# A change to a kernel

A Trainium2 kernel in raw Bass for eight cores. Each change is traced through the code before it is run; then its result is given, and at the end why.

## The inputs

The reference program's inputs, by name, type and shape, before any split over the cores:

~~~text
L0_attn_x: float32 [4, 2048, 2048]
L0_attn_Wq: float32 [2048, 1024]
L0_attn_Wk: float32 [2048, 1024]
L0_attn_Wkg1: float32 [2048, 16]
L0_attn_Wkg2: float32 [16, 1024]
L0_attn_bkg2: float32 [1024]
L0_attn_Wv: float32 [2048, 2048]
L0_attn_Wg: float32 [2048, 2048]
L0_attn_bg: float32 [2048]
L0_attn_Wo: float32 [2048, 2048]
L0_ffn_w_gate: float32 [8192, 2048]
L0_ffn_w_up: float32 [8192, 2048]
L0_ffn_w_down: float32 [2048, 8192]
~~~

## The kernel

This version passes the check below. Parts that the changes do not touch are left out, as marked.

~~~python
import contextlib
import numpy as np
import concourse.bass as bass
import concourse.mybir as mybir
from concourse.bass_utils import run_bass_kernel_spmd
F32 = mybir.dt.float32
BF16 = mybir.dt.bfloat16
FP16 = mybir.dt.float16
FP8 = mybir.dt.float8e4
I8T = mybir.dt.int8
AF = mybir.ActivationFunctionType
OP = mybir.AluOpType
AX = mybir.AxisListType
D = 2048
H = 8
DV = 256
CH = 128
TOK = 1024
NCH = TOK // CH
GA = 512
CPG = GA // CH
NG = TOK // GA
I8 = 8192
EPS = 1e-5
# ... lines 25 to 32 left out
def tile_cols(w, m=128):
    di, no = w.shape
# ... lines 35 to 45 stand in the diff
    def __call__(self, instr, sem=None):
        sem = self.sem if sem is None else sem
        self.n[sem.name] = self.n.get(sem.name, 0) + 1
        self.last = (sem, self.n[sem.name])
        instr.then_inc(sem, 1)
        return self.last
    def wait(self):
        if self.last:
            self.h.wait_ge(*self.last)
    def need(self, tok):
        if tok and self.met.get(tok[0].name, 0) < tok[1]:
            self.met[tok[0].name] = tok[1]
# ... lines 58 to 137 stand in the diff
            ns[e.slot] += 1
            e.nstore = ns[e.slot]
        if e.of is not None:
            nl[e.slot] += 1
# ... lines 142 to 159 stand in the diff
        free = sorted(free, key=lambda x: (x < nq, x)) if rot < nq else free
# ... lines 161 to 177 left out
        self.b_hb, self.b_fw, self.b_ab, self.b_mx, self.b_bc, self.b_q = base
# ... lines 179 to 199 left out
        self.t_col = t + 1
        self.t_bc = t + 2
# ... lines 202 to 204 left out
        while len(self.t_qc) < nq:
# ... lines 206 to 209 left out
            while len(self.t_qc) < len(self.t_q) and ab > 0 and self.t_q[len(self.t_qc)] <= t:
                self.t_qc.append(t)
                ab -= 2.0
# ... lines 213 to 230 stand in the diff
        us = [("v", d, c)] + ([("s", d, 0), ("s", d, 1)] if c == 1 else []) if d < 4 else []
        for u in us + ([("g", d - 1, c)] if d else []):
# ... lines 233 to 242 left out
def pj(g, j):
    return 15 - j if g else j
def build():
    nc = bass.Bass("TRN2", target_bir_lowering=False)
    din = lambda name, shape: nc.dram_tensor(name, shape, F32, kind="ExternalInput").ap()
    x_own = din("x_own", [TOK, D])
# ... lines 249 to 268 left out
    RA = lambda name, shape, dt: top.enter_context(nc.sbuf_tensor(name, shape, dt))
    SEM = lambda name: top.enter_context(nc.semaphore(name))
# ... lines 271 to 273 left out
    s_col = RA("s_col", [128, 4], F32)
    is_col = RA("is_col", [128, 4], F32)
    s127 = RA("s127", [128, 4], F32)
    sred = RA("sred", [128, 4], F32)
    scol = RA("scol", [128, 128], F32)
    mvx = RA("mvx", [128, 2, 2], F32)
    rstdx = RA("rstdx", [128, 2], F32)
    rstdo = RA("rstdo", [128, 2 * NCH], F32)
# ... lines 282 to 287 stand in the diff
    gcol = RA("gcol", [128, CPG], F32)
    deq8 = [RA(f"deq8_{g}", [128, CPG], F32) for g in range(2)]
    hpm_t, idh_t = hi_t[:, 0:256], hi_t[:, 256:384]
    idf_t, ones_t, bg_c = cf_t[:, 0:128], cf_t[:, 128:256], cf_t[:, 256:272]
# ... lines 292 to 296 left out
    KB = 1024
    O_X, O_R, O_P0, O_K, O_Q0, O_Q1 = 0, 32 * KB, 64 * KB, 96 * KB, 128 * KB, 144 * KB
    O_W, O_M = 160 * KB, 184 * KB
    assert BASE + O_M + 20 * KB <= nc.sbuf_usable_end
    def AT(name, shape, dt, off):
        return nc.alloc_sbuf_tensor_at(name, shape, dt, offset=BASE + off)
# ... lines 303 to 313 stand in the diff
    Z = AT("Z", [128, H, 16, 128], BF16, O_P0)
# ... lines 315 to 342 left out
    P_T = [AT(f"P_T{g}", [128, 16, 512], BF16, (O_Q0, O_Q1)[g]) for g in range(2)]
    v_p = AT("v_p", [128, NCH, 2 * DV], BF16, O_M)
    ketm = AT("ketm", [128, 2, 2, 2, CH], BF16, O_M + 8 * KB)
    amT = AT("amT", [128, 2, 2, 2, CH], BF16, O_M + 10 * KB)
# ... lines 347 to 355 stand in the diff
    psh = [t[:].bitcast(FP16) for t in ps]
# ... lines 357 to 384 left out
    s_rm, s_re = SEM("proj_mm"), SEM("proj_evacuated")
# ... lines 386 to 389 left out
    s_om, s_oe = SEM("o_mm"), SEM("o_copied")
    s_ov, s_or, s_on = SEM("o_var"), SEM("o_rstd"), SEM("o_normed")
    s_wo = [SEM(f"wo_loaded{b}") for b in range(4)]
# ... lines 393 to 405 stand in the diff
    s_fw, s_ab, s_mx = SEM("butterfly_final"), SEM("abs_done"), SEM("max_taken")
    s_mr, s_mtp = SEM("max_ready"), SEM("max_transposed")
    s_dg, s_bc, s_bcc = SEM("diag_ready"), SEM("bcast_mm"), SEM("bcast_copied")
    s_q8, s_xq = SEM("q_int8"), SEM("q_bf16")
# ... lines 410 to 418 left out
    def wait_slot(h, e):
        if e.i < RING:
            return
        prev = ENTS[e.i - RING]
        if prev.step is not None:
# ... lines 424 to 429 stand in the diff
            return tern_d[i * 128:(i + 1) * 128, :]
# ... lines 431 to 442 left out
    def tensor_program(t):
# ... lines 444 to 644 left out
        for d in range(5):
            e, f = d - 1, d - 2
            for c in range(NCH):
# ... lines 648 to 660 left out
                if e >= 0:
# ... lines 662 to 700 stand in the diff
        def prep_transposes(x, c):
            t.wait_ge(s_xh, x.n * CPG + c + 1)
            if x.n == 0 and c == 0:
                t.wait_ge(s_b4e, n_b4)
                t.wait_ge(s_tu, 7 * H)
                t.wait_ge(s_oe, 4 * NCH)
# ... lines 707 to 715 left out
        def hadamard_quad(x, q):
# ... lines 717 to 722 left out
            for jo in range(4):
# ... lines 724 to 729 left out
                                  rhs=src[:, j * 512:(j + 1) * 512], start=(j == 0), stop=(j == 3))
# ... lines 731 to 739 stand in the diff
            mm.then_inc(s_mtp, 1)
        def broadcast(x, i):
            diag = SLOTS[x.n][x.M if i else x.spare].bitcast(F32)[:, 512:1024]
            t.wait_ge(s_dg, x.b_bc + i + 1)
            if i:
                t.wait_ge(s_bcc, x.b_bc + i)
            t.matmul(out=bank7[:, 0:512], lhsT=ones_t, rhs=diag, start=True,
# ... lines 747 to 755 stand in the diff
                if step == x.t_col:
# ... lines 757 to 761 left out
        def wait_tile(e):
            if e.job is not None:
                t.wait_ge(s_ter, e.job.count)
            else:
                t.wait_ge(s_tl[e.slot], 16 * e.nload)
# ... lines 767 to 777 stand in the diff
        def down(step):
# ... lines 779 to 785 left out
            for tok in range(CPG):
# ... lines 787 to 797 left out
                if k4 == 15:
# ... lines 799 to 814 stand in the diff
        for tile in (t1p[0], t1p[1], t1o):
# ... lines 816 to 842 left out
        def k_decay(n, half):
            w, c = 2 * n + half, x_chunk(n)
            v.wait_ge(s_kp, w + 1)
# ... lines 846 to 851 stand in the diff
        v.wait_ge(s_cst[1], 16 * 2)
# ... lines 853 to 858 left out
        for n in range(8):
            x_norm(n + 2)
            x_stats(n + 3)
# ... lines 862 to 873 stand in the diff
        own(v.memset(rmask[:, :, 0:1], 0.0))
        own.wait()
# ... lines 876 to 1006 left out
        o_norm(3)
# ... lines 1008 to 1063 stand in the diff
        def stats(src, c):
            for i in range(4):
                own(v.bn_stats(out=bst[:, c, 6 * i:6 * i + 6], in_=src[:, i * 512:(i + 1) * 512]))
        def aggregate(c, sem=None):
# ... lines 1068 to 1074 stand in the diff
        def butterfly(x, p):
# ... lines 1076 to 1164 left out
        def final_sum(g, c):
# ... lines 1166 to 1172 left out
            for h in range(2):
                own(v.tensor_tensor(out=out_t[c][h], in0=y_t[g][c][:, h * 1024:(h + 1) * 1024],
# ... lines 1175 to 1188 stand in the diff
                        butterfly(x, p)
# ... lines 1190 to 1200 left out
# ... lines 1201 to 1247 stand in the diff
            if step < NGU:
# ... lines 1249 to 1258 left out
# ... lines 1259 to 1267 stand in the diff
        def sum_some(n):
            for _, j in zip(range(n), sums):
                weight_abs(j)
# ... lines 1271 to 1304 left out
        own(s.activation(out=rstdx[:, 0:1], in_=cst_t[:, 1:2], func=AF.Ln, bias=EPS))
# ... lines 1306 to 1321 left out
        for q in range(32):
# ... lines 1323 to 1326 left out
            s.activation(out=Z[:, 4 * half:4 * half + 4, j, :],
                         in_=ps[q % 4][:, 0:512].rearrange("p (h f) -> p h f", h=4),
# ... lines 1329 to 1335 stand in the diff
# ... lines 1336 to 1356 left out
        for m in range(16):
            h, half = m // 2, m % 2
            s.wait_ge(s_km, m + 1)
            s.activation(out=kq[:, h, 4 * half:4 * half + 4, 0, :],
                         in_=ps[m % 4][:, 0:512].rearrange("p (c f) -> p c f", c=4),
                         func=AF.Copy).then_inc(s_ke, 1)
# ... lines 1363 to 1369 stand in the diff
                gate_own(h + 1)
# ... lines 1371 to 1377 stand in the diff
            s.activation(out=o_h[:, 2 * e:2 * e + 2, c, :],
                         in_=ps[6 + n % 2][:, 0:512].rearrange("p (h f) -> p h f", h=2),
                         func=AF.Copy).then_inc(s_oe, 1)
        def gate_sig(e, n):
            r, h, oc, half = RU[("g", e, n)], 2 * e + n // 4, n // 2 % 2, n % 2
            s.wait_ge(s_rm, r + 1)
# ... lines 1384 to 1393 left out
        for d in range(5):
            e, f = d - 1, d - 2
            for c in range(NCH):
# ... lines 1397 to 1400 left out
                if d == 4 and c == 6:
# ... lines 1402 to 1436 stand in the diff
        def inv_std(sem):
# ... lines 1438 to 1443 stand in the diff
                s.wait_ge(s_hb, u + 1)
                s.activation(out=P2[1][:, 48 + half * 8:56 + half * 8, c * 128:(c + 1) * 128],
                             in_=bank16[u % 3].rearrange("p (j f) -> p j f", j=8),
                             func=AF.Copy).then_inc(s_hbe, 1)
# ... lines 1448 to 1459 left out
        def widen(x, i):
            s.wait_ge(s_q8, x.b_q + i + 1)
# ... lines 1462 to 1473 stand in the diff
        def beside_last(step):
            for x in XF:
# ... lines 1476 to 1478 left out
# ... lines 1479 to 1505 stand in the diff
                if d % 16 == 15:
                    for tok in range(CPG):
                        s.wait_ge(s_dnb, d // 16 * 4 + tok + 1)
                        s.activation(out=y_t[g][tok][:, cb * 512:(cb + 1) * 512],
                                     in_=ps[tok][:, 0:512], func=AF.Copy,
                                     scale=deq8[g][:, tok:tok + 1]).then_inc(s_dev, 1)
# ... lines 1512 to 1517 left out
    def gpsimd_program(p):
# ... lines 1519 to 1566 left out
        p.wait_ge(s_rm, RU[("s", 3, 1)] + 1)
        load_wo(0)
        load_wg(6)
# ... lines 1570 to 1582 stand in the diff
        for j in FJOBS:
            e = j.entry
            if e and e.stored:
                p.wait_ge(s_ter, j.count)
# ... lines 1587 to 1602 left out
    def sync_program(y):
        def load_x(n):
            c = x_chunk(n)
            if n >= 2:
                y.wait_ge(s_lx, n - 1)
            src = x_pre if n < 8 else x_own
# ... lines 1609 to 1618 stand in the diff
        load_x(0)
        y.dma_start(out=bk_tmp[64:65, :], in_=bkg2).then_inc(s_cst[1], 16)
        load_x(1)
# ... lines 1622 to 1635 stand in the diff
                y.wait_ge(s_st[e.of.slot], 16 * e.of.nstore)
                y.dma_start(out=tq[e.slot][:].rearrange("p j c -> p (j c)"), in_=copy_of(e.what)
                            ).then_inc(s_tl[e.slot], 16)
# ... lines 1639 to 1654 left out
    had = hadamard(128) * np.float32(HS)
    after = (jj > ii).astype(np.float32)
    bias = f(inp["L0_attn_bkg2"]).reshape(1, 1024)
# ... lines 1658 to 1708 left out
~~~

## The check

Each version is built for the chip and then run in the instruction-level simulator with its race detector on. The run must end, and the outputs must be finite and agree with the reference within bounds. A version can fail by a data race, a semaphore race, a deadlock, NaN or inf, wrong values, a read of memory that it has not written, or a refusal by the build. The simulator fills memory that was never written with NaN and refuses most reads of bytes that still belong to an earlier tile. The race detector takes semaphore waits and drains, with what follows from them, as order. Queue order serves between TensorE's matmuls and transposes, except in the row-tile case below; on another engine it does not order a compute instruction's write after an earlier compute instruction's read, whatever the distance. It also counts as data races, when nothing orders them, two engines on one PSUM bank and 32-partition quadrant, reads included; two matmuls from different row tiles of one tiling mode into one bank and quadrant; and two Pool instructions in which different Q7 cores both read or both write the same 16 partitions, the cores being counted from each operand's start partition. A wait on an engine's compute instruction covers its earlier compute instructions. Most reads of SBUF or PSUM bytes last written under another tensor's name are refused, padding included.

## Change 1, to the kernel above

~~~diff
--- before.py
+++ after.py
@@ -35,11 +35,10 @@
     t = w.reshape(di // 128, 128, no // m, m).transpose(2, 1, 0, 3)
     return np.ascontiguousarray(t.reshape(no // m * 128, di // 128 * m))
 HS = 0.125
-WO1 = -34
+WO0, WO1 = -32, -16
 NS = 32
-NA = 22
 RING = 6
-NWF = 3
+SUMS_ATT = "av" * 8 + "vav" * 8 + "a" * 56
 class Own:
     def __init__(self, h, sem):
         self.h, self.sem, self.n, self.last, self.met = h, sem, {}, None, {}
@@ -58,80 +57,103 @@
             self.h.wait_ge(*tok)
 def gate_up_order():
     alone, both = list(range(NS)), list(range(NS, 64))
-    items = [(oc, (0,)) for oc in alone[:NA]]
-    rest = alone[NA:]
-    for i, oc in enumerate(both):
-        items.append((oc, (0, 1)))
-        if i < len(rest):
-            items.append((rest[i], (0,)))
-    items += [(oc, (1,)) for oc in alone]
-    return items
-ITEMS = gate_up_order()
-STEPS_GU = [(kind, oc, grps) for oc, grps in ITEMS for kind in "gu"]
+    steps = [("g", oc, (0,)) for oc in alone] + [("g", oc, (0, 1)) for oc in both]
+    for a, b in zip(alone, both):
+        steps += [("u", b, (0, 1)), ("u", a, (0,))]
+    steps.append(("g", 0, (1,)))
+    for oc in alone[1:]:
+        steps += [("g", oc, (1,)), ("u", oc - 1, (1,))]
+    return steps + [("u", NS - 1, (1,))]
+STEPS_GU = gate_up_order()
 NGU = len(STEPS_GU)
 NSTEP = NGU + 128
 def unit_table():
-    table, k, item = [], 0, 0
+    table, k = [], 0
     for kind, oc, grps in STEPS_GU:
-        units = []
-        for i, g in enumerate(grps):
-            units.append((k, g, item + i))
-            k += 1
-        if kind == "u":
-            item += len(grps)
-        table.append(units)
+        table.append([(k + i, g) for i, g in enumerate(grps)])
+        k += len(grps)
     return table, k
 UNITS, NUNIT = unit_table()
-LAST_UNIT = [max(k for us in UNITS for k, g, _ in us if g == gg) for gg in range(2)]
-FIRST_U1 = min(s for s in range(NGU) if STEPS_GU[s][0] == "u" and 1 in STEPS_GU[s][2])
+LAST_UNIT = [max(k for us in UNITS for k, g in us if g == gg) for gg in range(2)]
+FIRST_UP = min(s for s in range(NGU) if STEPS_GU[s][0] == "u")
+FIRST_1 = min(s for s in range(NGU) if 1 in STEPS_GU[s][2])
+FIRST_C = max(s for s in range(NGU) if 0 in STEPS_GU[s][2]) + 1
+T8, T9 = FIRST_C + 1, NGU + 2
 class Entry:
     def __init__(self, i, what, step):
         self.i, self.slot, self.what, self.step = i, i % RING, what, step
         self.job, self.of, self.stored, self.nstore, self.nload = None, None, False, 0, 0
 class Job:
-    def __init__(self, n, what, entry, pos, count, col):
-        self.n, self.slot, self.what, self.entry = n, n % NWF, what, entry
-        self.pos, self.count, self.col = pos, count, col
+    def __init__(self, n, what, entry, pos, eng, count, slot, prev):
+        self.n, self.what, self.entry, self.pos = n, what, entry, pos
+        self.eng, self.count, self.slot, self.prev = eng, count, slot, prev
+        self.nth = prev.nth + 1 if prev else 1
+        self.col = 64 * (what[0] == "u") + what[1]
 def entry_table():
     ents, at_step, jobs, first = [], [], [], {}
-    nsum, nter = 0, 0
-    def add_sum(what):
-        nonlocal nsum
-        nsum += 1
-        jobs.append(Job(len(jobs), what, None, len(ents) - 1, nsum, (nsum - 1) % 128))
-    def add(what, step):
-        nonlocal nter
+    count, last, turn = {"a": 0, "v": 0, "t": 0}, {}, [0]
+    sums = iter([(kind, i) for kind in "gud" for i in range(64)])
+    sums_left = {"g": 64, "u": 64, "d": 64}
+    JOB, COPY = 3.35, 0.84
+    def add_job(what, entry, eng, slots):
+        count[eng] += 1
+        slot = slots[turn[0] % len(slots)]
+        turn[0] += 1
+        jobs.append(Job(len(jobs), what, entry, entry.i if entry else len(ents) - 1, eng, count[eng],
+                        slot, last.get(slot)))
+        last[slot] = jobs[-1]
+    def add_sum(eng, slots):
+        what = next(sums)
+        sums_left[what[0]] -= 1
+        add_job(what, None, eng, slots)
+    def add(what, step, slots):
         e = Entry(len(ents), what, step)
         ents.append(e)
         if what in first:
             e.of = first[what]
             e.of.stored = True
         else:
-            nter += 1
             first[what] = e
-            e.job = Job(len(jobs), what, e, e.i, nter, None)
-            jobs.append(e.job)
+            add_job(what, e, "t", slots)
+            e.job = jobs[-1]
         return e
-    for kind in "gu":
-        for i in range(64):
-            add_sum((kind, i))
-    nd, nsd, once_more = 0, 0, 0
+    for eng in SUMS_ATT:
+        add_sum(eng, (0, 1, 2))
+    pe, dma, nd, sd = 0.0, 0.0, 0, None
     for s, (kind, oc, grps) in enumerate(STEPS_GU):
-        at_step.append(add((kind, oc), s))
-        if kind == "u" and len(grps) == 2:
-            for _ in range(2):
-                add_sum(("d", nsd))
-                nsd += 1
-        if kind == "u" and grps == (1,):
-            once_more += 1
-            if once_more > 2:
-                add(("d", nd), None)
+        slots = (0, 1, 2) if s < 10 or s >= FIRST_C - 2 else (0, 1, 2, 3, 4, 5, 6)
+        new = (kind, oc) not in first
+        at_step.append(add((kind, oc), s, slots))
+        dma = max(dma, pe - 8.0) + (JOB + COPY * (oc < NS) if new else COPY)
+        pe = max(pe, dma - 8.0) + 3.45 * len(grps) + (3.6 if T8 <= s < T8 + 16 else 0.0)
+        n = 0
+        while n < len(grps) and s >= NS - 2:
+            if sums_left["u"] and (dma + JOB <= pe or sums_left["u"] > FIRST_UP - 6 - s):
+                add_sum("a", slots)
+                dma += JOB
+            elif sums_left["d"] and not sums_left["u"] and dma + JOB <= pe:
+                add_sum("a", slots)
+                dma += JOB
+                sd = s
+            elif sd and not sums_left["d"] and s > sd + 3 and dma + JOB + COPY <= pe:
+                add(("d", nd), None, slots)
                 nd += 1
+                dma += JOB + COPY
+            else:
+                break
+            n += 1
     for s in range(128):
-        if s % 3 != 2 and nd < 64:
-            add(("d", nd), None)
+        slots = (0, 1, 2, 7)
+        if s >= nd and s < 64:
+            nd = s + 1
+            dma += JOB
+        at_step.append(add(("d", s % 64), NGU + s, slots))
+        dma = max(dma, pe - 8.0) + COPY
+        pe += 3.9
+        if nd < 64 and dma + JOB + COPY <= pe:
+            add(("d", nd), None, slots)
             nd += 1
-        at_step.append(add(("d", s % 64), NGU + s))
+            dma += JOB + COPY
     ns, nl = [0] * RING, [0] * RING
     for e in ents:
         if e.stored:
@@ -142,18 +164,24 @@
             e.nload = nl[e.slot]
     return ents, at_step, jobs
 ENTS, ENT_AT, JOBS = entry_table()
-NSUM = 128
-SUMS, FJOBS = JOBS[:NSUM], JOBS[NSUM:]
+SUMS, FJOBS = JOBS[:len(SUMS_ATT)], JOBS[len(SUMS_ATT):]
+def sums_done(kind, eng):
+    return max([j.count for j in JOBS if j.entry is None and j.eng == eng and
+                "gud".index(j.what[0]) <= "gud".index(kind)], default=0)
 def upto(step):
     return ENT_AT[min(step + 2, NSTEP - 1)].i + 1
 def jobs_of_step(step):
     lo = upto(step - 1) if step > -1 else 0
     return [j for j in FJOBS if lo <= j.pos < upto(step)]
-STEP_SD = 1 + max(s for s in range(NGU) for j in jobs_of_step(s) if j.entry is None)
-assert min(s for s in range(NSTEP) for j in jobs_of_step(s) if j.what[0] == "d" and j.entry) > STEP_SD + 2
+STEP_SUM = [None] + [1 + max(s for s in range(NGU) for j in jobs_of_step(s)
+                             if j.entry is None and j.what[0] == kind) for kind in "ud"]
+for m in (1, 2):
+    assert min(s for s in range(NSTEP) for j in jobs_of_step(s)
+               if j.what[0] == "gud"[m] and j.entry) > STEP_SUM[m] + 1
 class Transform:
-    def __init__(self, n, nq, rot, t_had, vfree, afree, base):
+    def __init__(self, n, nq, rot, t_had, vfree, afree, base, prep=None):
         self.n, self.nq = n, nq
+        self.t_stats, self.t_xh, self.t_tr = prep or ([], [], [])
         self.had = [t_had + q for q in range(nq)]
         self.out = [nq + q if q < rot else q - rot for q in range(nq)]
         free = [x for x in range(nq + 4) if x not in self.out]
@@ -213,18 +241,23 @@
             t += 1
             vb, ab = vfree(t), afree(t)
         self.t_end = t
-T8 = max(s for s in range(NGU) if 0 in STEPS_GU[s][2]) + 2
-T9 = NGU + 2
 XF = [
-    Transform(0, 4, 4, WO1 + 13, lambda t: 9.0, lambda t: 9.0, (8, 0, 0, 0, 0, 0)),
-    Transform(1, 4, 4, 16, lambda t: 1.7, lambda t: 1.7, (32, 4, 4, 3, 2, 4)),
+    Transform(0, 4, 4, -13, lambda t: 9.0, lambda t: 9.0, (8, 0, 0, 0, 0, 0),
+              ([-22 + 2 * c for c in range(4)], [-21 + 2 * c for c in range(4)],
+               [-20 + 2 * c for c in range(4)])),
+    Transform(1, 4, 4, 4, lambda t: 1.7, lambda t: 1.7, (32, 4, 4, 3, 2, 4),
+              ([-12 + 4 * c for c in range(4)], [1, 1, 2, 2], [2, 2, 3, 3])),
     Transform(2, 16, 2, T8, lambda t: 5.3 if t < T8 + 16 else 2.2, lambda t: 2.0,
               (48, 8, 8, 6, 4, 8)),
     Transform(3, 16, 2, T9, lambda t: 5.3 if t < T9 + 16 else 3.4, lambda t: 2.5,
               (112, 24, 24, 21, 5, 24))]
-STATS_AT = [[WO1 + 2 + c for c in range(4)], [2 * c for c in range(4)]]
-STEP0 = min(XF[0].t_end + 1, 0)
-assert XF[0].t_end <= 0 and XF[1].t_end <= 2 * NA
+assert XF[0].t_end <= 0 and XF[1].t_end < FIRST_1 and STEP_SUM[1] > XF[1].t_bc + 2
+DOWN_FIRST = STEP_SUM[2] + 2 < XF[2].t_col
+assert DOWN_FIRST or XF[2].t_bc + 2 < STEP_SUM[2] and STEP_SUM[2] + 2 < NGU
+def wo_order(G, u):
+    if G:
+        return u % 4, u // 4
+    return (u // 4, u % 4) if u < 8 else (2 + u % 2, (u - 8) // 2)
 RU, B4, n_ru, n_b4 = {}, {}, 0, 0
 for d in range(5):
     for c in range(NCH):
@@ -282,6 +315,9 @@
     bst = RA("bst", [128, CPG, 24], F32)
     mv = RA("mv", [128, CPG, 2], F32)
     rstd = RA("rstd", [128, CPG], F32)
+    bstw = RA("bstw", [128, CPG, 24], F32)
+    mvw = RA("mvw", [128, CPG, 2], F32)
+    rstdw = RA("rstdw", [128, CPG], F32)
     amx = RA("amx", [128, CPG], F32)
     am1 = [RA(f"am1_{g}", [128, CPG], F32) for g in range(2)]
     kcol = RA("kcol", [128, CPG], F32)
@@ -303,11 +339,11 @@
     P2 = [AT("P2_0", [128, 64, 512], FP16, O_P0), AT("P2_1", [128, 64, 512], FP16, O_X)]
     x_res = AT("x_res", [128, NCH, D], BF16, O_X)
     xq = [AT(f"xq{g}", [128, 16, 512], BF16, (O_Q0, O_Q1)[g]) for g in range(2)]
-    wfb = [AT(f"wfb{i}", [128, D], F32, O_W + 8 * KB * i) for i in range(NWF)]
+    wfb = [AT(f"wfb{i}", [128, D], F32, off) for i, off in enumerate(
+        [O_W + 8 * KB * i for i in range(3)] + [O_X + 8 * KB * i for i in range(4)] + [O_M + 8 * KB])]
     tq = [AT(f"tq{i}", [128, 16, 128], FP8, O_M + 2 * KB * ((i - 2) % RING + (4 if i < 2 else 0)))
           for i in range(RING)]
-    g_scr = [AT(f"g_scr{i}", [128, 512], FP16, O_M + (8 + i) * KB) for i in range(2)]
-    sig_scr = [AT(f"sig_scr{i}", [128, 512], FP16, O_M + (10 + i) * KB) for i in range(2)]
+    sig_scr = [AT(f"sig_scr{i}", [128, 512], FP16, O_M + (8 + i) * KB) for i in range(4)]
     bc_g = [AT(f"bc_g{i}", [128, 512], F32, O_M + (12 + 2 * i) * KB) for i in range(2)]
     wk_t = AT("wk_t", [128, 16, 1024], BF16, O_X)
     xT = AT("xT", [128, 16, 1024], BF16, O_R)
@@ -347,9 +383,6 @@
     T_s = [AT(f"T_s{i}", [128, 2, DV], F32, O_M + (12 + 2 * i) * KB) for i in range(2)]
     S_b = [AT(f"S_b{i}", [128, 2, DV], BF16, O_M + (16 + i) * KB) for i in range(2)]
     wo_s = [AT(f"wo_s{b}", [128, 16, 512], BF16, O_P0 + 16 * KB * b) for b in (1, 0, 2, 3)]
-    bstw = AT("bstw", [128, CPG, 24], F32, O_M + 19 * KB)
-    mvw = AT("mvw", [128, CPG, 2], F32, O_M + 19 * KB + 512)
-    rstdw = AT("rstdw", [128, CPG], F32, O_M + 19 * KB + 640)
     a_t = [AT(f"a_t{c}", [128, D], FP16, O_M + 4 * KB * c) for c in range(CPG)]
     ps = [top.enter_context(nc.psum_tensor(f"ps{i}", [128, 512], F32)) for i in range(8)]
     psb = [t[:].bitcast(BF16) for t in ps]
@@ -393,13 +426,14 @@
     s_wm, s_we = SEM("wo_mm"), SEM("wo_evacuated")
     s_xl = [SEM(f"x_res_loaded{g}") for g in range(2)]
     s_av, s_ar, s_x1 = SEM("attn_var"), SEM("attn_rstd"), SEM("x1_ready")
-    s_wab, s_sr, s_sm, s_sc2 = SEM("weight_abs"), SEM("stat_red"), SEM("stat_mm"), SEM("stat_scale")
+    s_wab, s_wav = SEM("weight_abs"), SEM("weight_abs_vector")
+    s_sr, s_sm, s_sc2 = SEM("stat_red"), SEM("stat_mm"), SEM("stat_scale")
     s_x1s, s_x1l = SEM("x1_saved"), SEM("x1_loaded")
-    s_wfl = [SEM(f"wf_loaded{i}") for i in range(NWF)]
+    s_wfl = [SEM(f"wf_loaded{i}") for i in range(8)]
     s_wsc, s_ter = SEM("weight_scaled"), SEM("weight_ternary")
     s_st = [SEM(f"tern_stored{i}") for i in range(RING)]
     s_tl = [SEM(f"tern_loaded{i}") for i in range(RING)]
-    s_gu, s_gue, s_sig = SEM("gu_mm"), SEM("gu_evacuated"), SEM("g_sigmoid")
+    s_gu, s_gue, s_sig, s_sg = SEM("gu_mm"), SEM("gu_evacuated"), SEM("g_sigmoid"), SEM("g_silu")
     s_dn, s_dnb, s_dev = SEM("dn_tile_used"), SEM("dn_bank_done"), SEM("dn_evacuated")
     s_pv, s_pr, s_xh = SEM("prep_var"), SEM("prep_rstd"), SEM("xhat_ready")
     s_hb, s_hbe = SEM("had_bank_done"), SEM("had_bank_evacuated")
@@ -424,6 +458,10 @@
             h.wait_ge(*used(prev.step))
         if prev.stored:
             h.wait_ge(s_st[prev.slot], 16 * prev.nstore)
+    def job_loaded(h, j):
+        h.wait_ge(s_wfl[j.slot], 16 * j.nth)
+    def wait_job(h, j):
+        h.wait_ge({"a": s_wab, "v": s_wav, "t": s_ter}[j.eng], j.count)
     def copy_of(what):
         kind, i = what
         if kind == "d":
@@ -662,39 +700,35 @@
                     if d == 4 and c == 6:
                         chunk(e, 7)
                     gates(e, c)
-        def wo_unit(G, cb, ci, w, js):
-            bank = ci if G == 0 else cb
+        def wo_part(G, u, js):
+            cb, ci = wo_order(G, u)
             for j in js:
-                mm = t.matmul(out=ps[bank][:, 0:512], lhsT=P_T[G][:, pj(G, j), ci * 128:(ci + 1) * 128],
+                mm = t.matmul(out=ps[u % 4][:, 0:512],
+                              lhsT=P_T[G][:, pj(G, j), ci * 128:(ci + 1) * 128],
                               rhs=wo_s[cb][:, j, :], start=(j == 0), stop=(j == 15))
             if js[-1] == 15:
                 mm.then_inc(s_wm, 1)
+        def wo_unit(G, u):
+            if G == 0 and u in (4, 8, 9):
+                t.wait_ge(s_wo[wo_order(G, u)[0]], 16)
+            t.wait_ge(s_we, 16 * G + u - 3)
+            wo_part(G, u, range(16))
         t.wait_ge(s_re, n_ru)
         t.wait_ge(s_amk, 16)
         t.wait_ge(s_b4e, B4[("o", 5, 1)] + 1)
         t.wait_ge(s_wo[0], 16)
         for ci in range(CPG):
-            wo_unit(0, 0, ci, ci, range(12))
+            wo_part(0, ci, range(12))
         for h in (6, 7):
             o_transposes(h, 0)
             o_transposes(h, 1)
         t.wait_ge(s_b4e, n_b4)
         for ci in range(CPG):
-            wo_unit(0, 0, ci, ci, range(12, 16))
-        for cb in range(1, 4):
-            t.wait_ge(s_wo[cb], 16)
-            for ci in range(CPG):
-                w = cb * 4 + ci
-                t.wait_ge(s_we, w - 3)
-                wo_unit(0, cb, ci, w, range(16))
-        def wo_second(w):
-            ci, cb = w // 4, w % 4
-            t.wait_ge(s_we, 16 + w - 3)
-            wo_unit(1, cb, ci, 16 + w, range(16))
-        def weight_sums(n, cols):
+            wo_part(0, ci, range(12, 16))
+        def weight_sums(n):
             t.wait_ge(s_sr, n + 1)
-            t.wait_ge(s_oe, 4 * NCH) if n == 0 else t.wait_ge(s_bcc, 4)
-            t.matmul(out=ps[7][:, 0:cols], lhsT=ones_t, rhs=sred[:, 0:cols], start=True,
+            t.wait_ge(s_oe, 4 * NCH) if n == 0 else t.wait_ge(s_bcc, 4 if n == 1 or DOWN_FIRST else 5)
+            t.matmul(out=ps[7][:, 0:1], lhsT=ones_t, rhs=sred[:, 0:1], start=True,
                      stop=True).then_inc(s_sm, 1)
         bank16 = psh[4:7]
         max16, bank7 = psh[7], ps[7]
@@ -731,9 +765,9 @@
                 mm.then_inc(s_hb, 1)
         def max_transposes(x):
             t.wait_ge(s_mr, x.n + 1)
-            t.wait_ge(s_bcc, x.b_bc) if x.b_bc else t.wait_ge(s_sc2, 1)
-            if x.n == 2:
-                t.wait_ge(s_sc2, 2)
+            if x.b_bc:
+                t.wait_ge(s_bcc, x.b_bc)
+            t.wait_ge(s_sc2, (1, 1, 3 if DOWN_FIRST else 2, 3)[x.n])
             for c in range(CPG):
                 mm = t.transpose(out=max16[:, c * 128:(c + 1) * 128],
                                  in_=SLOTS[x.n][x.M][:, c * 128:(c + 1) * 128], identity=idh_t)
@@ -747,9 +781,8 @@
                      stop=True).then_inc(s_bc, 1)
         def beside(step):
             for x in XF:
-                if x.n < 2:
-                    c = step - (x.had[0] - 5)
-                    if 0 <= c < CPG:
+                for c, at in enumerate(x.t_tr):
+                    if at == step:
                         prep_transposes(x, c)
                 if step in x.had:
                     hadamard_quad(x, step - x.had[0])
@@ -767,11 +800,12 @@
         def gate_up(step):
             e = ENT_AT[step]
             wait_tile(e)
-            for k, g, item in UNITS[step]:
-                t.wait_ge(s_xq, 4 * (g + 1))
+            for k, g in UNITS[step]:
                 if k >= 4:
                     t.wait_ge(s_gue, k - 3)
                 for j in range(16):
+                    if j % 4 == 0 and step in (0, FIRST_1):
+                        t.wait_ge(s_xq, 4 * g + j // 4 + 1)
                     mm = t.matmul(out=ps[k % 4][:, 0:512], lhsT=tq[e.slot][:, j, :],
                                   rhs=xq[g][:, j, :], start=(j == 0), stop=(j == 15))
                 mm.then_inc(s_gu, 1)
@@ -799,16 +833,15 @@
                     mm.then_inc(s_dnb, 1)
             if k4 < 15:
                 mm.then_inc(s_dn, 1)
-        for step in range(WO1, 0):
-            if step == WO1:
-                weight_sums(0, 2)
+        weight_sums(0)
+        for step in range(WO0 + 4, 0):
             beside(step)
-            if step < WO1 + 16:
-                wo_second(step - WO1)
+            wo_unit(step >= WO1, step - (WO1 if step >= WO1 else WO0))
         for step in range(NSTEP):
             beside(step)
-            if step == STEP_SD + 1:
-                weight_sums(1, 1)
+            for n in (1, 2):
+                if step == STEP_SUM[n] + 1:
+                    weight_sums(n)
             gate_up(step) if step < NGU else down(step)
     def vector_program(v):
         own = Own(v, own_v)
@@ -846,6 +879,12 @@
             v.wait_ge(s_dec, w + 1)
             v.tensor_tensor(out=kp[:, c, half * 512:(half + 1) * 512], in0=ps[half][:, 0:512],
                             in1=dec[half][:], op=OP.mult).then_inc(s_kpe, 1)
+        sums = iter([j for j in SUMS if j.eng == "v"])
+        def weight_abs(n):
+            for _, j in zip(range(n), sums):
+                job_loaded(v, j)
+                own(v.tensor_reduce(out=scol[:, j.col:j.col + 1], in_=wfb[j.slot][:], axis=AX.X,
+                                    op=OP.add, apply_absolute_value=True), s_wav)
         x_stats(0)
         x_norm(0)
         v.wait_ge(s_cst[0], 16 * 5)
@@ -862,12 +901,15 @@
             t1_copy(n + 1)
             k_decay(n, 0)
             k_decay(n, 1)
+            weight_abs(1)
         for i in range(7):
             if i + 10 < 16:
                 x_norm(i + 10)
             if i + 11 < 16:
                 x_stats(i + 11)
             t1_copy(9 + i)
+            weight_abs(2)
+        weight_abs(2)
         v.wait_ge(s_lx, 16)
         own(v.memset(rmask[:], 1.0))
         own.wait()
@@ -1008,56 +1050,48 @@
         for h in (6, 7):
             gate_o(h, 0)
             gate_o(h, 1)
-        def wo_stats(G, cb, ci):
-            v.wait_ge(s_we, 16 * G + (cb * 4 + ci if G == 0 else ci * 4 + cb) + 1)
-            own(v.bn_stats(out=bstw[:, ci, 6 * cb:6 * cb + 6], in_=a_t[ci][:, cb * 512:(cb + 1) * 512]))
-        def wo_aggr(G, ci, sem):
-            own.wait()
-            if G and ci == 0:
-                v.wait_ge(s_x1, CPG)
-            own(v.bn_aggr(out=mvw[:, ci, :], in_=bstw[:, ci, :]), sem)
+        def wo_stats(G, u):
+            cb, ci = wo_order(G, u)
+            v.wait_ge(s_we, 16 * G + u + 1)
+            a = a_t[ci % 2 if G else ci]
+            own(v.bn_stats(out=bstw[:, ci, 6 * cb:6 * cb + 6], in_=a[:, cb * 512:(cb + 1) * 512]))
+            if cb == 3:
+                own.wait()
+                own(v.bn_aggr(out=mvw[:, ci, :], in_=bstw[:, ci, :]), s_av)
         def x1_sum(G, ci):
-            v.wait_ge(s_ar, ci + 2 if G else 1)
-            tok = own(v.tensor_scalar(out=a_t[ci][:], in0=a_t[ci][:], scalar1=mvw[:, ci, 0:1],
+            a = a_t[ci % 2 if G else ci]
+            v.wait_ge(s_ar, 4 * G + ci + 1)
+            tok = own(v.tensor_scalar(out=a[:], in0=a[:], scalar1=mvw[:, ci, 0:1],
                                       scalar2=rstdw[:, ci:ci + 1], op0=OP.subtract, op1=OP.mult))
             v.wait_ge(s_xl[G], 16)
             own.need(tok)
-            own(v.tensor_tensor(out=x_res[:, 4 * G + ci, :], in0=x_res[:, 4 * G + ci, :],
-                                in1=a_t[ci][:], op=OP.add), s_x1)
-        def weight_sums(n, lo, hi):
-            if n == 0:
-                v.wait_ge(s_wab, 128)
-                for m in range(2):
-                    i = v.tensor_reduce(out=sred[:, m:m + 1], in_=scol[:, 64 * m:64 * m + 64],
-                                        axis=AX.X, op=OP.add)
-                    own(i, s_sr if m else None)
-            else:
-                v.wait_ge(s_wab, 192)
-                own(v.tensor_reduce(out=sred[:, 0:1], in_=scol[:, 0:64], axis=AX.X, op=OP.add), s_sr)
-        def weight_scales(n, lo, hi):
+            own(v.tensor_tensor(out=x_res[:, 4 * G + ci, :], in0=x_res[:, 4 * G + ci, :], in1=a[:],
+                                op=OP.add), s_x1)
+        def weight_sums(n):
+            lo = 64 * (n == 1)
+            v.wait_ge(s_wab, sums_done("gud"[n], "a"))
+            v.wait_ge(s_wav, sums_done("gud"[n], "v"))
+            if n:
+                v.wait_ge(s_sm, n)
+            own(v.tensor_reduce(out=sred[:, 0:1], in_=scol[:, lo:lo + 64], axis=AX.X, op=OP.add), s_sr)
+        def weight_scales(n):
+            col = slice(n, n + 1)
             v.wait_ge(s_sm, n + 1)
-            own(v.tensor_scalar(out=s_col[:, lo:hi], in0=ps[7][:, 0:hi - lo], scalar1=1.0 / (D * I8),
+            own(v.tensor_scalar(out=s_col[:, col], in0=ps[7][:, 0:1], scalar1=1.0 / (D * I8),
                                 scalar2=EPS, op0=OP.mult, op1=OP.max))
             own.wait()
-            own(v.tensor_scalar(out=s127[:, lo:hi], in0=s_col[:, lo:hi], scalar1=1.0 / 127.0,
+            own(v.tensor_scalar(out=s127[:, col], in0=s_col[:, col], scalar1=1.0 / 127.0,
                                 scalar2=None, op0=OP.mult, op1=OP.bypass))
-            own(v.reciprocal(out=is_col[:, lo:hi], in_=s_col[:, lo:hi]), s_sc2)
-        for cb in range(4):
-            for ci in range(CPG):
-                wo_stats(0, cb, ci)
-        weight_sums(0, 0, 2)
-        for ci in range(CPG):
-            wo_aggr(0, ci, s_av if ci == CPG - 1 else None)
-        for ci in range(CPG):
-            x1_sum(0, ci)
-        own.wait()
-        weight_scales(0, 0, 2)
+            own(v.reciprocal(out=is_col[:, col], in_=s_col[:, col]), s_sc2)
+        weight_sums(0)
         bank7, max16 = ps[7], psh[7]
         written = [{} for _ in XF]
-        scaled, up_unit = [None] * len(XF), {}
+        scaled = [None] * len(XF)
         def clamp(e):
             v.wait_ge(s_wsc, e.job.count)
             wait_slot(v, e)
+            if e.i == 2:
+                v.wait_ge(s_x1, NCH)
             v.tensor_scalar(out=tq[e.slot][:].rearrange("p j c -> p (j c)"),
                             in0=wfb[e.job.slot][:].bitcast(I8T)[:, 0:D], scalar1=1.0, scalar2=-1.0,
                             op0=OP.min, op1=OP.max, saturate=False).then_inc(s_ter, 1)
@@ -1068,7 +1102,9 @@
             own.wait()
             own(v.bn_aggr(out=mv[:, c, :], in_=bst[:, c, :]), sem)
         def xhat(x, c):
-            v.wait_ge(s_pr, x.n + 1)
+            v.wait_ge(s_pr, x.n * CPG + c + 1)
+            if x.n == 1 and c == 0:
+                v.wait_ge(s_xq, 4)
             v.tensor_scalar(out=xh[c], in0=x_res[:, x.n * CPG + c, :], scalar1=mv[:, c, 0:1],
                             scalar2=rstd[:, c:c + 1], op0=OP.subtract,
                             op1=OP.mult).then_inc(s_xh, 1)
@@ -1175,14 +1211,14 @@
                                     in1=x1_t[g][c][:, h * 1024:(h + 1) * 1024], op=OP.add), s_fo)
         def beside(step):
             for x in XF:
-                if x.n < 2:
-                    if step in STATS_AT[x.n]:
-                        c = STATS_AT[x.n].index(step)
-                        v.wait_ge(s_x1, CPG * (x.n + 1))
+                for c, at in enumerate(x.t_stats):
+                    if at == step:
+                        x1_sum(x.n, c)
+                        own.wait()
                         stats(x_res[:, x.n * CPG + c, :], c)
-                        aggregate(c, s_pv if c == CPG - 1 else None)
-                    c = step - (x.had[0] - 6)
-                    if 0 <= c < CPG:
+                        aggregate(c, s_pv)
+                for c, at in enumerate(x.t_xh):
+                    if at == step:
                         xhat(x, c)
                 for p in range(len(x.pairs)):
                     if x.t_pair[p] == step:
@@ -1201,47 +1237,50 @@
                 for i in range(x.nq):
                     if x.t_q[i] == step:
                         quantise(x, i)
+        pending = []
+        def silu(keep):
+            while len(pending) > keep:
+                n, P, tok = pending.pop(0)
+                v.wait_ge(s_sig, n + 1)
+                own.need(tok)
+                silu_at[0] = own(v.tensor_tensor(out=P, in0=P, in1=sig_scr[n % 4][:], op=OP.mult), s_sg)
+        silu_at, n_gate = [None], [0]
         def gate_up(step):
             kind, oc, _ = STEPS_GU[step]
-            if step == FIRST_U1:
+            if step == FIRST_C:
                 v.wait_ge(s_x1s, 16)
-                v.wait_ge(s_xq, 8)
-            for k, g, item in UNITS[step]:
-                gs = g_scr[item % 2]
+                for slot in range(3, 7):
+                    wait_job(v, [j for j in JOBS if j.slot == slot][-1])
+            if step in (FIRST_UP, NGU - 1):
+                silu(0)
+            for k, g in UNITS[step]:
+                P = P2[g][:, oc, :]
+                v.wait_ge(s_gu, k + 1)
                 if kind == "g":
-                    v.wait_ge(s_gu, k + 1)
-                    if item >= 2:
-                        v.wait_ge(s_gue, up_unit[item - 2] + 1)
-                    v.tensor_tensor(out=gs[:], in0=ps[k % 4][:, 0:512], in1=bc_g[g][:],
-                                    op=OP.mult).then_inc(s_gue, 1)
-                    continue
-                up_unit[item] = k
-                v.wait_ge(s_sig, item + 1)
-                tok = own(v.tensor_tensor(out=gs[:], in0=gs[:], in1=sig_scr[item % 2][:],
-                                          op=OP.mult))
-                v.wait_ge(s_gu, k + 1)
-                own.need(tok)
-                v.scalar_tensor_tensor(out=P2[g][:, oc, :], in0=ps[k % 4][:, 0:512],
-                                       scalar=s127[:, 1:2], in1=gs[:], op0=OP.mult,
-                                       op1=OP.mult).then_inc(s_gue, 1)
-        for step in range(WO1, 0):
+                    tok = own(v.tensor_tensor(out=P, in0=ps[k % 4][:, 0:512], in1=bc_g[g][:],
+                                              op=OP.mult), s_gue)
+                    pending.append((n_gate[0], P, tok))
+                    n_gate[0] += 1
+                    silu(1)
+                else:
+                    own.need(silu_at[0])
+                    own(v.scalar_tensor_tensor(out=P, in0=ps[k % 4][:, 0:512], scalar=s127[:, 1:2],
+                                               in1=P, op0=OP.mult, op1=OP.mult), s_gue)
+        for step in range(WO0, 0):
             beside(step)
-            if step == WO1 + 18:
+            if step == WO0 + 4:
+                weight_scales(0)
+            if step == -7:
                 for j in jobs_of_step(-1):
                     clamp(j.entry)
-            w = step - WO1
-            if 0 <= w < 16:
-                wo_stats(1, w % 4, w // 4)
-                if w % 4 == 3:
-                    wo_aggr(1, w // 4, s_av)
-            if w >= 4 and w % 4 == 0 and w <= 16:
-                x1_sum(1, w // 4 - 1)
+            wo_stats(int(step >= WO1), step - (WO1 if step >= WO1 else WO0))
         for step in range(NSTEP):
             beside(step)
-            if step == STEP_SD:
-                weight_sums(1, 2, 3)
-            if step == STEP_SD + 1:
-                weight_scales(1, 2, 3)
+            for n in (1, 2):
+                if step == STEP_SUM[n]:
+                    weight_sums(n)
+                if step == STEP_SUM[n] + 1:
+                    weight_scales(n)
             for j in jobs_of_step(step):
                 if j.entry:
                     clamp(j.entry)
@@ -1259,9 +1298,9 @@
     def scalar_program(s):
         own = Own(s, own_a)
         s.wait_ge(s_set, 1)
-        sums = iter(SUMS)
+        sums = iter([j for j in SUMS if j.eng == "a"])
         def weight_abs(j):
-            s.wait_ge(s_wfl[j.slot], 16 * (j.n // NWF + 1))
+            job_loaded(s, j)
             w = wfb[j.slot][:]
             s.activation(out=w, in_=w, func=AF.Abs,
                          accum_out=scol[:, j.col:j.col + 1]).then_inc(s_wab, 1)
@@ -1329,7 +1368,7 @@
                          func=AF.Copy).then_inc(s_ze, 1)
             if q % 4 == 1 and q // 4 < 7:
                 x_transposed(9 + q // 4)
-            if q % 4 >= 2 and q < 26:
+            if q % 4 == 3:
                 sum_some(1)
         def gate_own(h):
             s.wait_ge(s_zo, h + 1)
@@ -1363,7 +1402,7 @@
             if m == 13:
                 gate_own(0)
                 decays(0)
-            elif m % 2:
+            elif m % 2 and m > 1:
                 sum_some(1)
         for h in range(H):
             if h < 7:
@@ -1371,7 +1410,6 @@
             sum_some(1)
             if h < 7:
                 decays(h + 1)
-            sum_some(1)
         def o_copy(e, c):
             n = 8 * e + c
             s.wait_ge(s_om, n + 1)
@@ -1402,35 +1440,28 @@
                     o_copy(e, 7)
                 if e >= 0:
                     gate_sig(e, c)
-                sum_some(2 if 0 < d < 4 else 1)
+                sum_some(c not in (3, 7) if 0 < d < 4 else c % 2 == 0)
         o_rstd(3)
-        def wo_copy(w):
-            G, w = w // 16, w % 16
-            cb, ci = (w // 4, w % 4) if G == 0 else (w % 4, w // 4)
-            s.wait_ge(s_wm, 16 * G + w + 1)
+        def wo_copy(G, u):
+            cb, ci = wo_order(G, u)
+            s.wait_ge(s_wm, 16 * G + u + 1)
             if G and cb == 0:
-                s.wait_ge(s_x1, ci + 1)
-            if G == 0 and w == 0:
-                s.wait_ge(s_on, 4)
-            s.activation(out=a_t[ci][:, cb * 512:(cb + 1) * 512], in_=ps[w % 4][:, 0:512],
-                         func=AF.Copy).then_inc(s_we, 1)
+                s.wait_ge(s_x1, (1, 2, CPG + 1, CPG + 2)[ci])
+            s.activation(out=a_t[ci % 2 if G else ci][:, cb * 512:(cb + 1) * 512],
+                         in_=ps[u % 4][:, 0:512], func=AF.Copy).then_inc(s_we, 1)
+            if cb == 3:
+                wo_rstd(4 * G + ci)
         def wo_rstd(n):
             s.wait_ge(s_av, n + 1)
-            cols = slice(0, CPG) if n == 0 else slice(n - 1, n)
-            own(s.activation(out=rstdw[:, cols], in_=mvw[:, cols, 1], func=AF.Ln, bias=EPS))
+            col = slice(n % 4, n % 4 + 1)
+            own(s.activation(out=rstdw[:, col], in_=mvw[:, col, 1], func=AF.Ln, bias=EPS))
             own.wait()
-            own(s.activation(out=rstdw[:, cols], in_=rstdw[:, cols], func=AF.Exp, scale=-0.5), s_ar)
-        for w in range(16):
-            wo_copy(w)
-            sum_some(1)
-        for j in sums:
-            weight_abs(j)
-        wo_rstd(0)
+            own(s.activation(out=rstdw[:, col], in_=rstdw[:, col], func=AF.Exp, scale=-0.5), s_ar)
         bank16 = psh[4:7]
         def scale(j):
-            s.wait_ge(s_wfl[j.slot], 16 * (j.n // NWF + 1))
+            job_loaded(s, j)
             m = "gud".index(j.what[0])
-            s.wait_ge(s_sc2, 2 if m == 2 else 1)
+            s.wait_ge(s_sc2, m + 1)
             w = wfb[j.slot][:]
             s.activation(out=w.bitcast(I8T)[:, 0:D], in_=w, func=AF.Copy,
                          scale=is_col[:, m:m + 1]).then_inc(s_wsc, 1)
@@ -1438,6 +1469,13 @@
             own(s.activation(out=rstd[:], in_=mv[:, :, 1], func=AF.Ln, bias=EPS))
             own.wait()
             own(s.activation(out=rstd[:], in_=rstd[:], func=AF.Exp, scale=-0.5), sem)
+        def prep_rstd(x, c):
+            s.wait_ge(s_pv, x.n * CPG + c + 1)
+            if x.n:
+                s.wait_ge(s_xh, c + 1)
+            own(s.activation(out=rstd[:, c:c + 1], in_=mv[:, c, 1:2], func=AF.Ln, bias=EPS))
+            own.wait()
+            own(s.activation(out=rstd[:, c:c + 1], in_=rstd[:, c:c + 1], func=AF.Exp, scale=-0.5), s_pr)
         def transposed(x, c):
             for half in range(2):
                 u = x.n * 24 + 2 * c + half
@@ -1462,12 +1500,11 @@
             s.activation(out=XQ_DST[x.n][i], in_=int8_tile(x, i), func=AF.Copy).then_inc(s_xq, 1)
         def beside_first(step):
             for x in XF:
-                if x.n < 2:
-                    if step == x.had[0] - 7:
-                        s.wait_ge(s_pv, x.n + 1)
-                        inv_std(s_pr)
-                    c = step - (x.had[0] - 5)
-                    if 0 <= c < CPG:
+                for c, at in enumerate(x.t_stats):
+                    if at + 1 == step:
+                        prep_rstd(x, c)
+                for c, at in enumerate(x.t_tr):
+                    if at == step:
                         transposed(x, c)
                 if step in x.had:
                     hadamard_out(x, step - x.had[0])
@@ -1479,27 +1516,29 @@
                 for i in range(x.nq):
                     if x.t_qc[i] == step:
                         widen(x, i)
-        for step in range(WO1, 0):
-            if step == WO1 + 18:
+        for step in range(WO0, 0):
+            if step == -7:
                 for j in jobs_of_step(-1):
                     scale(j)
             beside_first(step)
-            w = step - WO1
-            if 0 <= w < 16:
-                wo_copy(16 + w)
-            if w >= 4 and w % 4 == 0 and w <= 16:
-                wo_rstd(w // 4)
+            wo_copy(int(step >= WO1), step - (WO1 if step >= WO1 else WO0))
+            if step < WO1:
+                sum_some(1)
             beside_last(step)
+        n_gate = 0
         for step in range(NSTEP):
             for j in jobs_of_step(step):
                 scale(j) if j.entry else weight_abs(j)
             beside_first(step)
             if step < NGU:
                 if STEPS_GU[step][0] == "g":
-                    for k, g, item in UNITS[step]:
+                    for k, g in UNITS[step]:
                         s.wait_ge(s_gue, k + 1)
-                        s.activation(out=sig_scr[item % 2][:], in_=g_scr[item % 2][:],
+                        if n_gate >= 4:
+                            s.wait_ge(s_sg, n_gate - 3)
+                        s.activation(out=sig_scr[n_gate % 4][:], in_=P2[g][:, STEPS_GU[step][1], :],
                                      func=AF.Sigmoid).then_inc(s_sig, 1)
+                        n_gate += 1
             else:
                 d = step - NGU
                 g, cb = d // 64, d // 16 % 4
@@ -1570,13 +1609,16 @@
         load_wg(7)
         p.wait_ge(s_b4, B4[("o", 3, 1)] + 1)
         load_wo(2)
+        def load_res(g):
+            p.dma_start(out=x_res[:, CPG * g:CPG * (g + 1), :],
+                        in_=x_own.rearrange("(c p) f -> p c f", p=128)[:, CPG * g:CPG * (g + 1), :]
+                        ).then_inc(s_xl[g], 16)
+        p.wait_ge(s_rm, RU[("v", 3, 7)] + 1)
+        load_res(0)
         p.wait_ge(s_b4, n_b4)
         load_wo(3)
         p.wait_ge(s_rm, n_ru)
-        for g in range(NG):
-            p.dma_start(out=x_res[:, CPG * g:CPG * (g + 1), :],
-                        in_=x_own.rearrange("(c p) f -> p c f", p=128)[:, CPG * g:CPG * (g + 1), :]
-                        ).then_inc(s_xl[g], 16)
+        load_res(1)
         p.wait_ge(s_x1, NCH)
         rows = lambda t: t.rearrange("(c p) f -> p c f", p=128)
         p.dma_start(out=rows(x1_d), in_=x_res[:]).then_inc(s_x1s, 16)
@@ -1609,10 +1651,17 @@
             y.dma_start(out=xin[n % 2][:], in_=src[c * 128:(c + 1) * 128, :]
                         ).then_inc(s_xin[n % 2], 16)
         src = {"g": wgt, "u": wut, "d": wdt}
+        seen = set()
         def load_job(j):
-            if j.n >= NWF:
-                prev = JOBS[j.n - NWF]
-                y.wait_ge(s_ter if prev.entry else s_wab, prev.count)
+            if j.prev:
+                wait_job(y, j.prev)
+            if j.slot not in seen and 3 <= j.slot < 7:
+                y.wait_ge(s_x1s, 16)
+                y.wait_ge(s_xh, 8)
+            if j.slot not in seen and j.slot == 7:
+                y.wait_ge(s_gue, NUNIT)
+                y.wait_ge(s_sg, 2 * 64)
+            seen.add(j.slot)
             kind, i = j.what
             y.dma_start(out=wfb[j.slot][:], in_=src[kind][i * 128:(i + 1) * 128, :]
                         ).then_inc(s_wfl[j.slot], 16)
@@ -1622,14 +1671,14 @@
         y.dma_start(out=cf_t[:], in_=c_f).then_inc(s_cst[1], 16)
         load_x(2)
         load_x(3)
-        for n in range(8):
-            load_job(JOBS[n])
+        for n in range(12):
             load_x(n + 4)
-        for n in range(8, NSUM):
-            load_job(JOBS[n])
-            if n % 3 == 0 and 12 + (n - 9) // 3 < 16:
-                load_x(12 + (n - 9) // 3)
-        njob = NSUM
+            load_job(JOBS[2 * n])
+            load_job(JOBS[2 * n + 1])
+        njob = 24
+        while njob < len(SUMS):
+            load_job(JOBS[njob])
+            njob += 1
         for e in ENTS:
             if e.of is not None:
                 wait_slot(y, e)
~~~

### Trace

1. Hunks in order, no judgement.
 - Constants: `NWF` and `NA` go. `SUMS_ATT = "av" * 8 + "vav" * 8 + "a" * 56` gives |abs| sums to ScalarE and VectorE.
 - Step order, `Job`, `entry_table`, `STEP_SUM`, `XF` timing, and new `wo_order`.
 - `bstw`, `mvw`, `rstdw` leave O_M+19K for their own tensors. `wfb` grows to 8 slots. `sig_scr` becomes 4 and `g_scr` goes.
 - New semaphores `s_wav` and `s_sg`, and eight `s_wfl`.
 - TensorE: `wo_part`/`wo_unit` on ps[u % 4], `weight_sums` one column, `s_xq` waited per quarter.
 - VectorE: `weight_abs` in both x loops, per-chunk attention norm, deferred silu in `P2`.
 - ScalarE: fewer `sum_some`, `prep_rstd`, sigmoid from `P2`.
 - Pool: `load_res` split. Sync: x loads interleaved with job loads, new first-use waits.

2. Sum counts. `SUMS_ATT` has 16 + 24 + 56 = 96 jobs: v = 8 + 16 = 24, a = 8 + 8 + 56 = 72. VectorE takes 8·1 + 7·2 + 2 = 24, which matches. Printed ScalarE calls: q loop 8, m loop 6 (3,5,7,9,11,15), h loop 8, d loop 4+18+4 = 26, Wo steps 16, total 64. The other 8 would be in left-out lines (1306 to 1321 or 1336 to 1356). The printed part does not contradict 72.

3. Do jobs reach VectorE in the first x loop? Sync runs `for n in range(12): load_x(n + 4); load_job(JOBS[2 * n]); load_job(JOBS[2 * n + 1])`. `load_x(m)` has `y.wait_ge(s_lx, m - 1)`: buffer `xin[m % 2]` must be free of x(m−2), so m−1 tiles are consumed.
 - VectorE trip n runs `x_norm(n + 2)`, `x_stats(n + 3)`, ..., `weight_abs(1)`, whose job is 2n+1.
 - n=0: job 1 sits behind `load_x(4)`, which needs s_lx ≥ 3, that is x0..x2. `x_norm(2)` has been issued. It meets.
 - n=7: job 15 sits behind `load_x(11)`, needing s_lx ≥ 10, x0..x9. `x_norm(9)` is in that trip. It meets, with no slack.

4. Second x loop: VectorE trip i runs `x_norm(i + 10)`, `x_stats(i + 11)`, `t1_copy(9 + i)`, `weight_abs(2)`. Jobs from 16 are v,a,v,v,a,v,...: 16 v, 17 a, 18 v, 19 v, 20 a, 21 v. Trip i=0 therefore takes jobs 16 and 18.
 - Sync n=8: `load_x(12)` needs s_lx ≥ 11, x0..x10. `x_norm(10)` precedes in trip i=0, so jobs 16 and 17 are loaded.
 - Sync n=9: `load_x(13)` needs s_lx ≥ 12, x0..x11. Only after it comes `load_job(JOBS[18])`.
 - VectorE in trip i=0 stands in `job_loaded(v, j)` for job 18. `x_norm(11)` is in trip i=1, behind that wait.
 Is there another path by which s_lx reaches 12? The increment is in left-out lines. The count m−1 guards the buffer of x(m−2). Its last printed-name reader is `x_norm`, since `x_stats(m)` runs a trip before `x_norm(m)`. An increment at `x_stats` would free `xin` before the normalisation reads it. VectorE later does `v.wait_ge(s_lx, 16)` before writing `rmask`, consistent with a count completed by all sixteen tiles. With the increment at the norm, s_lx stays at 11: Sync waits for VectorE, and VectorE waits for Sync.

5. Can ScalarE or slot order break the ring? Job 18 is loaded by the Sync queue only, in program order, after the wait for 12. No other queue issues it. Slots: 16, 17, 18 map to 1, 2, 0, whose previous users are jobs 13, 14, 15; these do not matter to the cycle. Trip i=1 would be worse: it needs jobs 19 and 21, and 21 sits behind `load_x(14)` at s_lx ≥ 13 while only 12 are available. The skew grows: VectorE takes three jobs of the list per trip while Sync passes two per x tile.

6. Did the old order have it? It had VectorE take no sums, so its x loop never waited on `s_wfl`; a Sync queue held at `load_x(13)` was freed by VectorE going on. The new `weight_abs` inside the loop closes the ring.

7. Attention output. Group 0: the cb=3 units are u=9,11,13,15 at steps −23,−21,−19,−17, and `x1_sum(0, c)` is at −22,−20,−18,−16, with s_ar ≥ c+1 each time. Group 1: cb=3 at −13,−9,−5,−1 and sums at −12,−8,−4,0. `a_t[ci % 2]` reuse waits s_x1 at 1, 2, 5, 6, each raised earlier than its unit at −16,−12,−8,−4. Banks: unit u waits s_we ≥ 16G+u−3, the evacuation of u−4. These close.

8. mv/rstd reuse. `aggregate` for XF[1] at −12 overwrites `mv[:, 0]` read by `xhat` at −21 on VectorE, where queue order is not enough. The `own.wait()` after `x1_sum` waits on a later VectorE instruction and covers it. ScalarE's `rstd` rewrite waits `s_xh` ≥ c+1. Closed.

9. Memory. tq2 lies on `a_t[0]`: its clamp waits `s_x1` ≥ 8, and `x1_sum(1, 3)` is in `beside(0)` just before. Job slots 3..6 lie on `x_res` and wait `s_x1s` and `s_xh` 8. Slot 7 covers `sig_scr` and `bc_g` and waits `s_gue` NUNIT (256) and `s_sg` 128; gates number 32+64+32 = 128. `sig_scr` is rewritten after s_sg ≥ n−3. Closed.

10. Xq: at FIRST_1 the wait climbs to 4+3+1 = 8, so TensorE's first group 1 result implies XF[1] finished, and VectorE's write at oc 32 follows `s_gu`. Closed.

11. Weighing. The ring of step 4 comes early, on every schedule, and does not depend on timing. It rests on `s_lx` counting consumed x tiles, which the `xin` guard requires though its increment is left out. Everything later examined closes. The forecast is that VectorE stops at the load of job 18 while Sync stops at `load_x(13)`, and the run never ends.

Verdict before the run: it deadlocks (chance of passing: 13 in 100).

### Result

The version deadlocked.

~~~text
DeadlockException: Deadlock detected!
simulate(): machine quiescent with 5 timeline(s) still parked — deadlock:
  Core 0: DVE waits for SP, SP waits for DVE.
  Core 0: DVE is stuck at I-12476 (EventSemaphore, just before kernel.py:886): wf_loaded0 (Sem177) is 96 and must be >= 112. SP I-19061 (DMACopy, kernel.py:1666) would add 16, but comes 3 instructions after I-19058, where SP is stuck; 83 more instructions would add to it.
  Core 0: SP is stuck at I-19058 (EventSemaphore, just before kernel.py:1651): ln_done (Sem111) is 11 and must be >= 12. DVE I-12480 (TensorScalarPtr, kernel.py:868) would add 1, but comes 4 instructions after I-12476, where DVE is stuck; 4 more instructions would add to it.
  Core 0: PE is stuck at I-966 (EventSemaphore, just before kernel.py:501): x_transposed_copied (Sem113) is 20 and must be >= 22. ACT I-16237 (Activation, kernel.py:1325) would add 1, but comes 9 instructions after I-16228, where ACT is stuck; 11 more instructions would add to it.
  Core 0: PL is stuck at I-18651 (EventSemaphore, just before kernel.py:1572): state_xk_mm (Sem123) is 8 and must be >= 32. PE I-992 (Matmult, kernel.py:558) would add 1, but comes 26 instructions after I-966, where PE is stuck; 23 more instructions would add to it.
  Core 0: ACT is stuck at I-16228 (EventSemaphore, just before kernel.py:1314): ln_var (Sem109) is 12 and must be >= 13. DVE I-12489 (BNStatsAggregate, kernel.py:863) would add 1, but comes 13 instructions after I-12476, where DVE is stuck; 3 more instructions would add to it.
~~~

## Trying a fix

Step 4 found it: DVE waits at line 886 for job 18 (`wf_loaded0` 96, needs 112), SP at `load_x(13)` for `ln_done` 12, which is 11. PE, PL and ACT follow. A repair must issue three jobs per x tile once VectorE's trips take two of every three.

~~~diff
--- before.py
+++ after.py
@@ -1672,9 +1672,10 @@
         load_x(2)
         load_x(3)
+        njob = 0
         for n in range(12):
             load_x(n + 4)
-            load_job(JOBS[2 * n])
-            load_job(JOBS[2 * n + 1])
-        njob = 24
+            for _ in range(2 if n < 8 else 3):
+                load_job(JOBS[njob])
+                njob += 1
         while njob < len(SUMS):
             load_job(JOBS[njob])
~~~

Trip i needs jobs up to 18 + 3i. They now precede `load_x(i + 13)`, while `load_x(i + 12)` needs only the count i + 11 already reached. Job k, from 18 to 27, waits for job k - 3, which VectorE took a trip earlier or ScalarE takes at q % 4 == 3, likely before it needs a later x tile. `njob` ends at 28 of 96. The main risk is a later fault in the attention or feed-forward part that this early stop hid. Chance of passing: 68 in 100.

The patched version passed the check.

The run confirms the patch for this check; the patched version was not run on a chip. It cures the fault: no wait is dropped, and VectorE keeps its 24 sums. The "must" before the diff is too strict: three jobs per x tile is one way, and what the order needs is that job 18 + 3i is issued ahead of `load_x(i + 13)` for i = 0, 1 and 2. It gives up some prefetch order: the loads of x13, x14 and x15 now stand behind one, two and three more jobs. That ScalarE takes its sum before it needs a later x tile was a guess at left-out lines, marked likely. No other printed place needs mending.

## Why change 1 failed

The deciding rule is in the code: a load in an in-order queue is not issued while a wait ahead of it stands, so the engine that waits for the load must not be the one whose later work would release that wait. In the kernel before the change the printed x loops took no sums, so VectorE did not wait on `s_wfl` there. The order does not depend on timing, so a chip would hang too (not run).

The trace in hindsight. The forecast was right, and step 4 decided it. The message names the missing `ln_done` increment as a TensorScalarPtr four instructions behind the VectorE wait, which settles the inference in step 4 about the left-out increment. Step 5 is false in "VectorE takes three jobs of the list per trip": `weight_abs(2)` takes two, and only its position in the list advances by three, because the job between them is ScalarE's. Step 2 leaves eight ScalarE sums to left-out lines; its printed total of 64 recounts correctly. The patched version passed, so no second fault was hidden that this check can see.

To carry over. When a compute loop gains waits on loads issued by an in-order queue that also waits on that loop's progress, compare for each trip the last load the trip needs with the progress count required ahead of it. Repeat this where the pattern changes, as here from "av" to "vav".
